# A change to a kernel

A Trainium2 kernel in raw Bass. Each change is traced through the code before it is run; then its result is given, and at the end why.

## The inputs

From the reference program:

~~~python
kernel_name = 'mk_macaron_d2_jaxref_r8_cc1d8a'
~~~

The reference program's inputs, by name, type and shape:

~~~text
L0_attn_in_features: float32 [8, 512, 128]
L0_attn_W_q: float32 [128, 128]
L0_attn_W_k: float32 [128, 128]
L0_attn_W_v: float32 [128, 128]
L0_attn_W_o: float32 [128, 128]
L0_ffn_router_w: float32 [128, 8]
L0_ffn_router_b: float32 [8]
L0_ffn_W1: float32 [8, 128, 512]
L0_ffn_b1: float32 [8, 512]
L0_ffn_W2: float32 [8, 512, 128]
L0_ffn_b2: float32 [8, 128]
L1_attn_rms_mix_w: float32 [128]
L1_attn_rms_ffn_w: float32 [128]
L1_attn_Wg: float32 [128, 128]
L1_attn_bg: float32 [128]
L1_attn_Wv: float32 [128, 128]
L1_attn_bv: float32 [128]
L1_attn_Wd: float32 [128, 128]
L1_attn_bd: float32 [128]
L1_attn_W_gate: float32 [384, 128]
L1_attn_W_up: float32 [384, 128]
L1_attn_W_out: float32 [128, 384]
L1_ffn_weight: float32 [128, 128]
L1_ffn_bias: float32 [128]
~~~

## The kernel

This version passes the check below. Parts that the changes do not touch are left out, as marked.

~~~python
from contextlib import ExitStack
import numpy as np
import concourse.bass as bass
from concourse import mybir
F32 = mybir.dt.float32
F32R = mybir.dt.float32r
BF16 = mybir.dt.bfloat16
U32 = mybir.dt.uint32
ALU = mybir.AluOpType
ACT = mybir.ActivationFunctionType
AX = mybir.AxisListType
NB = 8
S = 512
D = 128
NE = 8
# ... lines 16 to 18 left out
HH = 4
NG = NH // HH
SB = 256
ORDER = [(1, (0, 1)), (1, (2, 3, 4)), (1, (5, 6, 7)), (2, (0, 1, 2)), (2, (3, 4, 5)), (2, (6, 7))]
PHASES = len(ORDER)
USES = [(m, b) for m, batches in ORDER for b in batches]
UNIT = {x: q for q, x in enumerate(USES)}
class Phase:
    def __init__(self, f):
        self.units = len(ORDER[f][1])
        self.tiles, self.blocks = self.units * S // 128, (2 * self.units * S + NE * (SB - 1)) // SB
        self.unit, self.tile, self.block = 0, 0, 0
        if f:
            p = PHASE[f - 1]
            self.unit, self.tile, self.block = p.unit + p.units, p.tile + p.tiles, p.block + p.blocks
PHASE = []
for _f in range(PHASES):
    PHASE.append(Phase(_f))
OF_UNIT = [f for f in range(PHASES) for _ in range(PHASE[f].units)]
OF_TILE = [f for f in range(PHASES) for _ in range(PHASE[f].tiles)]
OF_BLOCK = [f for f in range(PHASES) for _ in range(PHASE[f].blocks)]
# ... lines 40 to 45 stand in the diff
TAILS = max(TAIL_LANE) + 1
def lane_before(b):
    return max([p for p in range(b) if TAIL_LANE[p] == TAIL_LANE[b]], default=-1)
WROW = 2048 + 2
WR = 4
PR = 10
SG = 4
YR = 5
QR = 3
NEG = -1.0e38
MAGIC = 1.5 * 2.0 ** 23
# ... lines 57 to 80 stand in the diff
    "mxa": ("D1.4 G1.1 D0.2 A1.6 D1.1 G1.1 A0.6 D2.2 D2.9 G1.4 P0.92 A0.6 P1.8 G1.6<3 D0.7<12,13", [(10, 11), (12, 14)], TAILS),
    "mxb": ("D1.4 G1.1 D0.2 A1.6 D1.1 G1.1 A0.6 D2.2 D2.9 G1.4 P0.92 A0.6 P1.8 G1.6<3 D0.7<12,13 S0.1+3",
           [(10, 11), (12, 14)], TAILS),
    "gated": ("D1.4 G1.1 D0.8 G1.1 A1.6<2 A1.2<3,4 P0.57 A0.6 P1 A0.69 P1<7 A0.69 P1<7 A0.69 D2.6 P0.57 D2.9 G1.1 A1.2 P0.57 "
           "A0.6 P1<20 A0.66 D0.72 P1<20 D0.72 P1<20 A0.66<25,26 D0.72 P1<20 D0.72 P1<20 A0.66<30,31 D0.72 P1<20 "
           "D0.72<34,37 P2.6 G1.4<16 D0.68<36,37",
           [(6, 7), (8, 9), (10, 11), (12, 13), (15, 16), (19, 20), (21, 23), (24, 25), (26, 28), (29, 30), (31, 33), (34,
            35), (36, 38)], TAILS),
}
SLACK = 0.1
def last_tile(f):
    return PHASE[f].tile + PHASE[f].tiles - 1
def last_block(f):
    return PHASE[f].block + PHASE[f].blocks - 1
def follows(stage, u, k):
    if stage == "sload":
        return [("split", u - SG, 2)]
    if stage == "split":
# ... lines 99 to 105 stand in the diff
    if stage == "route":
        if k == 0:
            return [("prep", PHASE[u].unit + j, 9) for j in range(PHASE[u].units)]
        return [("comb", last_tile(u - 2), 1)] if u >= 2 else []
    if stage == "scat":
        return [("route", OF_TILE[u], 1)]
    if stage == "wload":
        return [("route", OF_BLOCK[u], 1), ("res", 2 * (u - WR) + 1, 0), ("yout", u - WR, 0), ("split", NE - 1, 3)]
    if stage == "zin":
        return [[("scat", last_tile(OF_BLOCK[u]), 0), ("zin", u - 2, 1)], [("hid", 2 * (u - 2) + 1, 0)], [], []][k]
    if stage == "hid":
        return [[("zin", u // 2, 3), ("wload", u // 2, 0)], [("res", u - 4, 0)], []][k]
    if stage == "res":
        return [("hid", u, 2)] + ([("yout", u // 2 - 1, 0)] if u % 2 == 0 else [])
    if stage == "yout":
        return [[("res", 2 * u + 1, 0), ("yout", u - 2, 1)], [("yout", u - 2, 3)], [], []][k]
    if stage == "comb":
        return [("yout", last_block(OF_TILE[u]), 3), ("comb", u - YR, 1)] if k == 0 else []
    if stage == "proj":
        if k == 0:
            return [("comb", 4 * UNIT[1, u] + 3, 1), ("proj", u - 1, 5)]
        if k == 3:
            return [("proj", u - 1, 21)]
        return [("stack", NG * (u - 2) + 3, 0)] if k in (13, 21) else [("val", NG * (u - 2) + 3, 2)] if k == 23 else []
    if stage == "stack":
        return [("proj", u // NG, 21), ("scor", 5 * (u - QR) + 4, 0)]
    if stage == "maxi":
        return [("stack", u // 5, 0)] if k == 0 else [("mrow", u // 5 - 1, 0)]
    if stage == "mrow":
        return [[("maxi", 5 * u + 4, 2), ("mrow", u - 1, 1)], [("mrow", u - 1, 3)], [], []][k]
    if stage == "scor":
        ring = [("val", (u - PR // 2) // 5, (0, 0, 1, 1, 2)[(u - PR // 2) % 5])]
        return ring + [("mrow", u // 5, 3)] if k == 0 else ring if k < 3 else []
    if stage == "val":
        return [[("scor", 5 * u + 1, 4), ("val", u - 1, 3), ("proj", u // NG, 23)], [("scor", 5 * u + 3, 4)],
                [("scor", 5 * u + 4, 4)], [("val", u - 1, 4)] if u % NG else [("val", u - 1, 4), ("heads", u // NG - 1, 2)],
                [("heads", u // NG - 1, 0)], []][k]
    if stage == "heads":
        return [[("val", NG * u + 3, 5)], [], [], []][k]
    if stage == "mxa":
        if k == 3 and TAIL_LANE[u] >= 2:
            return [("val", NB * NG - 1, 2)]
        return [("comb", 4 * UNIT[2, u] + 3, 1), ("mxb", lane_before(u), 14)] if k == 0 else [("wquant", 0, 5)] if k == 12 else []
# ... lines 149 to 153 left out
def timetable():
    counts = {"sload": NE, "split": NE, "wquant": 1, "prep": 2 * NB, "route": PHASES, "scat": NTILE, "wload": NBLK,
              "zin": NBLK, "hid": 2 * NBLK, "res": 2 * NBLK, "yout": NBLK, "comb": NTILE, "proj": NB, "stack": NB * NG,
              "maxi": 5 * NB * NG, "mrow": NB * NG, "scor": 5 * NB * NG, "val": NB * NG, "heads": NB, "mxa": NB, "gated": NB,
              "mxb": NB}
    plan, queues = {}, {}
    for stage, (text, holds, lanes) in STAGES.items():
        steps = []
        for k, item in enumerate(text.split()):
            item, _, after = item.partition("<")
            share, _, late = item[1:].partition("+")
            steps.append((item[0], float(share), float(late or 0.12), [int(x) for x in after.split(",")] if after else [k - 1]))
# ... lines 166 to 170 left out
    before, after = {}, {}
    for (stage, _, _), queue in queues.items():
        for at, (u, k) in enumerate(queue):
# ... lines 174 to 180 left out
        x, seen = todo.pop()
# ... lines 182 to 187 left out
    done, free, bank_free, bank_of, rows = {}, dict.fromkeys("SPDAG", 0.0), dict.fromkeys(POOL_BANKS, 0.0), {}, []
    heads = dict.fromkeys(queues, 0)
    known = {}
    while heads:
        best = None
        for key, at in heads.items():
            stage, _, engine = key
            u, k = queues[key][at]
            if key not in known:
                if any(x not in done for x in before[stage, u, k]):
                    continue
                known[key] = max([done[x] for x in before[stage, u, k]], default=0.0)
# ... lines 200 to 206 left out
        assert best, ("stuck", [(key, queues[key][at]) for key, at in heads.items()])
        start, _, key, u, k = best
        stage, _, engine = key
        steps, holds, ends = plan[stage]
        free[engine] = start + steps[k][1]
        done[stage, u, k] = free[engine] + steps[k][2]
# ... lines 213 to 215 left out
        if k in ends:
            bank_free[bank_of[stage, u, ends[k][0]][ends[k][1]]] = done[stage, u, k]
        rows.append((start, stage, u, k, engine))
        del known[key]
        heads[key] += 1
        if heads[key] == len(queues[key]):
            del heads[key]
    rows.sort(key=lambda r: r[0])
    return rows, bank_of
class Flow:
    def __init__(self, sems, steps, lane_of=None):
        self.sems, self.steps, self.count = sems, {s: i for i, s in enumerate(steps.split())}, [0] * len(sems)
# ... lines 228 to 234 left out
    def step(self, u, name):
        lane, n = self.place(u, name)
        assert self.count[lane] == n, (name, u, self.count, n)
        self.count[lane] += 1
        return self.sems[lane], 1
    def at(self, u, name):
        lane, n = self.place(u, name)
        return self.sems[lane], n + 1
class Waits:
    def __init__(self, e):
        self.e, self.seen = e, {}
    def wait_ge(self, sem, n):
        if self.seen.get(id(sem), 0) < n:
            self.e.wait_ge(sem, n)
            self.seen[id(sem)] = n
def build(nc, a, out):
    ctx = ExitStack()
    with ctx:
        def sb(name, shape, dt=F32):
            return ctx.enter_context(nc.sbuf_tensor(name, shape, dt))
        def sem(name):
            return ctx.enter_context(nc.semaphore(name))
        def flow(name, steps, lanes=1, lane_of=None):
            return Flow([sem(f"{name}_{i}") for i in range(lanes)], steps, lane_of)
        def tail_flow(name, steps):
            return flow(name, steps, TAILS, TAIL_LANE)
        bank = [ctx.enter_context(nc.psum_tensor(f"bank{i}", [128, 512], F32)) for i in range(8)]
        y_bank, v_bank = bank[2], bank[5]
# ... lines 263 to 265 left out
        zin_b = [sb(f"zin{i}", [128, SB // 128, 128]) for i in range(2)]
        zh = [sb(f"zh{i}", [128, 2, SB], F32R) for i in range(2)]
        hhi = [sb(f"hhi{i}", [128, 2, SB], F32R) for i in range(4)]
        hlo = [sb(f"hlo{i}", [128, 2, SB], F32R) for i in range(4)]
        yb = [sb(f"yb{i}", [128, SB]) for i in range(2)]
        yt = [sb(f"yt{i}", [128, SB // 128, 128]) for i in range(2)]
        yg = [sb(f"yg{i}", [128, 2, 128]) for i in range(YR)]
        Qs = [sb(f"Qs{i}", [128, HH // 2, S], F32R) for i in range(QR)]
        Ks = [sb(f"Ks{i}", [128, HH // 2, S], F32R) for i in range(QR)]
        P = sb("P", [128, PR, S])
# ... lines 276 to 292 left out
        identb = sb("identb", [128, 128], BF16)
        mask = sb("mask", [128, 128], BF16)
        tri, ones = sb("tri", [128, 128], BF16), sb("ones", [128, 128], BF16)
# ... lines 296 to 299 left out
        go_on, bt = small[:, 65:65 + 8 * TILES], small[:, 193:193 + 2 * NE].rearrange("p (e c) -> p e c", e=NE)
        biasb = small[:, 233:361]
        hb3, mhalf, hbias = small[:, 361:364], small[:, 364:368], small[:, 368:496]
        one8 = small[:, 496:504]
        rwt, rwr, rw0 = sb("rwt", [D, NE]), sb("rwr", [D, NE]), sb("rw0", [D, NE])
        o1, o2, cb = sb("o1", [128, TILES, 8]), sb("o2", [128, TILES, 8]), sb("cb", [128, TILES, 8], BF16)
        gate = sb("gate", [128, NB, 2, 4])
        rt = sb("rt", [128, 5, 8 * TILES])
        rs = sb("rs", [128, 24 + KB + 2 * TILES + 8 * EB])
        rk = sb("rk", [128, KB, 8])
        pos = sb("pos", [128, 2, 2, TILES], U32)
        ei = sb("ei", [128, 2, KB], U32)
        sm_a, sm_m = sb("sm_a", [128, 44]), sb("sm_m", [128, 104])
        sm_p, sm_f = [sb(f"sm_p{i}", [128, 144]) for i in range(2)], [sb(f"sm_f{i}", [128, 112]) for i in range(TAILS)]
        ix = [sb(f"ix{i}", [128, 4, 8], U32) for i in range(2)]
        qd = nc.dram_tensor("q_scratch", [2, NH, 32, S], F32, kind="Internal").ap()
        kd = nc.dram_tensor("k_scratch", [2, NH, 32, S], F32, kind="Internal").ap()
# ... lines 317 to 323 stand in the diff
        s_slot = [sem("s_slot0"), sem("s_slot1")]
        l_wt = [sem(f"l_wt{n}") for n in range(WR)]
        l_zin = [sem("l_zin0"), sem("l_zin1")]
        s_y = [sem("s_y0"), sem("s_y1")]
        l_yg = [sem(f"l_yg{n}") for n in range(YR)]
        s_qk = [sem("s_qk0"), sem("s_qk1")]
        l_stack = [sem(f"l_stack{n}") for n in range(QR)]
        l_row = [sem("l_row0"), sem("l_row1")]
        s_out = sem("s_out")
        d_init, p_init = flow("d_init", "identb rw half mask tri bank keys"), flow("p_init", "zero clear")
        p_split, a_split, d_split = flow("p_split", "w"), flow("a_split", "hi"), flow("d_split", "lo")
        t_prep = flow("t_prep", "z logits", 2)
        a_prep = flow("a_prep", "z zt e", 2)
        d_prep = flow("d_prep", "bn agg eps nm max dd ix fx den rec g1 g2 o1 o2 c", 2)
        p_prep = flow("p_prep", "rs", 2)
        t_route = flow("t_route", "n")
        d_route = flow("d_route", "t i c n e s b b2 p m1 p1 m2 p2 pos k k2 k3 ei")
        t_zin, a_zin, d_zin = flow("t_zin", "z"), flow("a_zin", "hi"), flow("d_zin", "lo")
        t_hid, a_hid, d_hid = flow("t_hid", "h"), flow("a_hid", "hi"), flow("d_hid", "lo")
        t_res, a_yout, t_yout = flow("t_res", "y"), flow("a_yout", "y t"), flow("t_yout", "t")
        d_comb = flow("d_comb", "y1 y2")
        t_proj = flow("t_proj", "z q0 q1 k0 k1 v")
        a_proj = flow("a_proj", "z zt qh kh")
        d_proj = flow("d_proj", "bn agg eps nm qc qs ql kc ks kl v")
        p_proj = flow("p_proj", "rs q k")
        t_max, d_max = flow("t_max", "s"), flow("d_max", "m0 m1")
        t_row, d_row, a_row = flow("t_row", "t"), flow("d_row", "m hi lo"), flow("a_row", "m")
        t_sc, a_sc, p_sc = flow("t_sc", "s"), flow("a_sc", "e0 e1"), flow("p_sc", "m0 m1")
        t_val, a_val, d_val = flow("t_val", "p0 p1 p2 t"), flow("a_val", "o"), flow("d_val", "rc h")
        t_head, a_head, d_head = flow("t_head", "h o"), flow("a_head", "h"), flow("d_head", "x")
        t_wq, a_wq = flow("t_wq", "w"), flow("a_wq", "abs w")
        d_wq = flow("d_wq", "am sc rc u p e r1 r2 r3 mn r o")
# ... lines 356 to 366 left out
        def blocks(ap):
            return ap.rearrange("p (j c) -> p j c", c=128)
        def shared(stage, u, k, i=0):
            return bank[bank_of[stage, u, k][i]][:, :]
        def follow(engine, stages):
            live = {}
            for _, stage, u, k, by in rows:
                if by == engine:
                    if (stage, u) not in live:
                        live[stage, u] = stages[stage](u)
                    next(live[stage, u])
            assert all(next(part, None) is None for part in live.values())
        def stat_views(sm_):
            st = sm_[:, 0:24].rearrange("p (j c) -> p j c", c=6)
            mv = sm_[:, 24:32].rearrange("p (j c) -> p j c", c=2)
            return st, mv, sm_[:, 32:36], sm_[:, 36:40], sm_[:, 40:44]
        M = sm_m[:, 40:56].rearrange("p (j h) -> p j h", j=4)
# ... lines 384 to 389 stand in the diff
                w.wait_ge(l_x[b], 16)
            else:
                w.wait_ge(*d_head.at(b, "x"))
        def slots_written(w, f):
            w.wait_ge(s_slot[f % 2], 32 * sum(PHASE[g].tiles for g in range(f % 2, f + 1, 2)))
        def pieces(e_):
            return e_[:, 0:2048].rearrange("p (a h c) -> p a h c", a=2, h=2)
        def last_row(n):
            return flat((tb[1][2], tb[1][3], tb[1][4], tb[0][4])[n % SG])
        def sync_program(e):
            w = Waits(e)
            def begin():
                e.dma_start(xs[:, 0, :, :], a["x"][0]).then_inc(l_x[0], 16)
                e.dma_start(ident[:, :], a["ident"]).then_inc(l_first, 16)
                e.dma_start(small[:, 0:361], a["small"]).then_inc(l_first, 16)
                e.dma_start(rw0[:, :], a["rwt"]).then_inc(l_first, 16)
                e.dma_start(rwr[:, :], a["rwr"]).then_inc(l_first, 16)
                e.dma_start(xs[:, 1, :, :], a["x"][1]).then_inc(l_x[1], 16)
# ... lines 408 to 420 stand in the diff
                e.dma_start(wqk[:, :, :], a["wqk"]).then_inc(l_att, 16)
                e.dma_start(wv[:, :], a["wv"]).then_inc(l_att, 16)
                e.dma_start(rot[:, :, :], a["rot"]).then_inc(l_att, 16)
                e.dma_start(wo[:, :], a["wo"]).then_inc(l_att, 16)
                e.dma_start(wg3[:, :, :], a["wg3"]).then_inc(l_late, 16)
                e.dma_start(wga[:, :], a["wga"]).then_inc(l_late, 16)
                e.dma_start(wup[:, :], a["wup"]).then_inc(l_late, 16)
                e.dma_start(wout[:, :, :], a["wout"]).then_inc(l_late, 16)
            def sload(n):
                if n >= SG:
# ... lines 431 to 438 stand in the diff
                e.dma_start(wd[128 * n:128 * n + 128, 0:2048], wt[n % WR][:, 0:2048].bitcast(F32)).then_inc(s_w[n % WR], 16)
                yield
# ... lines 441 to 447 stand in the diff
                e.dma_start(zin_b[u % 2][:, :, :], zd[f % 2][SB * k:SB * k + SB].rearrange("(p j) d -> p j d", p=128)
                            ).then_inc(l_zin[u % 2], 16)
                yield
            def yout(u):
                f = OF_BLOCK[u]
                k = u - PHASE[f].block
                w.wait_ge(*a_yout.at(u, "t"))
                e.dma_start(yd[f % 2][SB * k:SB * k + SB].rearrange("(p j) d -> p j d", p=128), yt[u % 2][:, :, :]
                            ).then_inc(s_y[u % 2], 16)
                yield
            def wload(u):
                f = OF_BLOCK[u]
                k = u - PHASE[f].block
                w.wait_ge(*d_route.at(f, "ei"))
                if u == 0:
                    w.wait_ge(s_bias, 16)
                    for n in range(WR):
                        w.wait_ge(s_w[n], 16 * (NE // WR))
# ... lines 466 to 468 left out
                row = e.value_load(ei[0:1, f % 2, k:k + 1], min_val=0, max_val=128 * (NE - 1))
                e.dma_start(wt[u % WR][:, :].bitcast(F32), wd[bass.DynSlice(row, 128), :]).then_inc(l_wt[u % WR], 16)
                yield
            def proj(b):
                par = b % 2
                for i, dst in enumerate((qd, kd)):
                    if b >= 2:
                        for n in range(NG * (b - 2), NG * (b - 1)):
                            w.wait_ge(l_stack[n % QR], 64 * (n // QR + 1))
                    w.wait_ge(*a_proj.at(b, ("qh", "kh")[i]))
                    w.wait_ge(*d_proj.at(b, ("ql", "kl")[i]))
                    for r in range(4):
                        low = (r // 2, r % 2)[i]
                        e.dma_start(dst[par, :, 8 * r:8 * r + 8, :], (ab[3], ab[0])[low][:, :]).then_inc(s_qk[par], 16)
                    yield
            def stack(n):
                b, g = divmod(n, NG)
                q_, k_ = Qs[n % QR], Ks[n % QR]
                w.wait_ge(s_qk[b % 2], 128 * (b // 2 + 1))
                w.wait_ge(*d_init.at(0, "keys"))
                if n >= QR:
                    w.wait_ge(*t_sc.at(5 * (n - QR) + 4, "s"))
                for s_ in range(2):
                    for dst, src in ((k_, kd), (q_, qd)):
                        e.dma_start(dst[64 * s_:64 * s_ + 32, :, :].bitcast(F32),
                                    src[b % 2, HH * g + s_:HH * g + HH:2].rearrange("p r t -> r p t")
                                    ).then_inc(l_stack[n % QR], 16)
                yield
            def mrow(n):
                q_ = Qs[n % QR]
                w.wait_ge(*a_row.at(n, "m"))
                w.wait_ge(l_stack[n % QR], 64 * (n // QR + 1))
                for h in range(HH):
                    p0 = 64 * (h % 2) + 32
                    e.dma_start(q_[p0:p0 + 2, h // 2, :].bitcast(F32), mr[2 * h:2 * h + 2, :].bitcast(F32)).then_inc(l_row[n % 2], 16)
                yield
            def mxb(b):
# ... lines 506 to 509 left out
            follow("S", {"sload": sload, "split": split, "wload": wload, "zin": zin, "yout": yout, "proj": proj, "stack": stack, "mrow": mrow,
# ... lines 511 to 513 left out
        def tensor_program(e):
# ... lines 515 to 518 left out
            def take(stage, u, k, *readers):
# ... lines 520 to 523 left out
                return bank[bk][:, :]
# ... lines 525 to 528 left out
            def prep(q):
                z, lane = zb[:, q % ZR, :, :], q % 2
                w.wait_ge(l_first, 64)
                w.wait_ge(*a_prep.at(q, "z"))
                w.wait_ge(*p_init.at(0, "zero"))
                turn(take("prep", q, 4, a_prep.at(q, "zt")), z).then_inc(*t_prep.step(q, "z"))
                yield
                o = take("prep", q, 6, d_prep.at(q, "ix"))
# ... lines 537 to 542 left out
            def route(f):
                o = take("route", f, 0, d_route.at(f, "p"))
                T = PHASE[f].tiles
                for q in range(PHASE[f].unit, PHASE[f].unit + PHASE[f].units):
                    w.wait_ge(*d_prep.at(q, "c"))
                w.wait_ge(*d_init.at(0, "tri"))
                c = cb[:, 0:T, :].rearrange("p j e -> p (j e)")
                mm(o[:, 0:8 * T], tri[:, :], c, True, False, skip_group_check=True)
                mm(o[:, 8 * T:16 * T], ones[:, :], c, False, True, skip_group_check=True).then_inc(*t_route.step(f, "n"))
                yield
            def zin(u):
                o = take("zin", u, 1, d_zin.at(u, "lo"))
# ... lines 555 to 570 left out
            def res(s):
# ... lines 572 to 576 left out
                o = y_bank[:, 0:SB]
# ... lines 578 to 586 left out
            def yout(u):
                o = take("yout", u, 1, a_yout.at(u, "t"))
# ... lines 589 to 591 left out
            def proj(b):
                z = ab[1][:, :]
                w.wait_ge(*a_proj.at(b, "z"))
                turn(take("proj", b, 4, a_proj.at(b, "zt")), blocks(ab[0][:, :])).then_inc(*t_proj.step(b, "z"))
                yield
                w.wait_ge(l_att, 64)
                for i, (k, name, reader) in enumerate(((6, "q0", "qc"), (8, "q1", "qs"), (14, "k0", "kc"), (16, "k1", "ks"))):
                    o = take("proj", b, k, d_proj.at(b, reader))
# ... lines 600 to 602 left out
                o = take("proj", b, 22, d_proj.at(b, "v"))
# ... lines 604 to 608 left out
            def pair(lhs, h, n, cols):
                return lhs[n % QR][64 * (h % 2):64 * (h % 2) + 34, h // 2, cols]
            def maxi(i):
                n, k = divmod(i, 5)
                take("maxi", i, 0, d_max.at(i, "m0"), d_max.at(i, "m1"))
                w.wait_ge(l_stack[n % QR], 64 * (n // QR + 1))
                w.wait_ge(*d_init.at(0, "mask"))
                def scores(a_, qb, col, start):
                    for s_ in range(2):
                        o, h, width, at = shared("maxi", i, 0, s_), 2 * a_ + s_, 128 * (qb + 1), (64 * s_, 0)
                        lhs, rhs = pair(Qs, h, n, slice(qb * 128, (qb + 1) * 128))[0:32], pair(Ks, h, n, slice(0, width))[0:32]
# ... lines 620 to 624 left out
                def diags(*cols):
                    for s_ in range(2):
                        for col in cols:
                            t = mm(shared("maxi", i, 0, s_)[:, col:col + 128], identb[:, :], mask[:, :], False, True,
# ... lines 629 to 644 left out
            def mrow(n):
                o = take("mrow", n, 1, a_row.at(n, "m"))
# ... lines 647 to 651 left out
            def scor(i):
# ... lines 653 to 655 left out
                def scores(a_, j, col, start):
                    for s_ in range(2):
                        o, h, at = shared("scor", i, 0, s_), 2 * a_ + s_, (64 * s_, 0)
                        lhs, rhs = pair(Ks, h, n, slice(j * 128, (j + 1) * 128)), pair(Qs, h, n, slice(j * 128, S))
# ... lines 660 to 676 left out
            def val(n):
# ... lines 678 to 684 left out
                w.wait_ge(*d_init.at(0, "bank"))
                w.wait_ge(*p_init.at(0, "clear"))
# ... lines 687 to 704 left out
                turn(o, blocks(ob[:, :])).then_inc(*t_val.step(n, "t"))
                yield
            def heads(b):
                o = take("heads", b, 0, a_head.at(b, "h"))
# ... lines 709 to 711 left out
                o = take("heads", b, 2, d_head.at(b, "x"))
# ... lines 713 to 738 left out
            def gated(b):
# ... lines 740 to 745 left out
                w.wait_ge(l_late, 64)
# ... lines 747 to 776 left out
            follow("P", {"prep": prep, "route": route, "zin": zin, "hid": hid, "res": res, "yout": yout, "proj": proj,
                         "maxi": maxi, "mrow": mrow, "scor": scor, "val": val, "heads": heads, "wquant": wquant,
                         "mxa": mx(0), "mxb": mx(1), "gated": gated})
        def vector_program(e):
            w = Waits(e)
            def begin():
                w.wait_ge(l_first, 64)
                e.memset(mhalf, -0.5)
                e.memset(one8, 1.0)
                e.memset(rt[:, 0, :], 0.0)
                e.tensor_scalar(hb3, b3, 0.5, None, ALU.mult)
                e.tensor_scalar(hbias, biasb, 0.5, None, ALU.mult)
                e.tensor_copy(identb[:, :], ident[:, :]).then_inc(*d_init.step(0, "identb"))
                e.tensor_tensor(rwt[:, :], rw0[:, :], rwr[:, :], ALU.subtract).then_inc(*d_init.step(0, "rw"))
                e.memset(ones[:, :], 1.0).then_inc(*d_init.step(0, "half"))
            def later():
                w.wait_ge(l_const, 48)
# ... lines 794 to 803 stand in the diff
                    t = e.bn_stats(st[:, j, :], src[:, j, :])
                t.then_inc(*f.step(u, names[0]))
                w.wait_ge(*f.at(u, names[0]))
                for j in range(4):
                    t = e.bn_aggr(mv[:, j, :], st[:, j, :])
                t.then_inc(*f.step(u, names[1]))
            def shift(sm_, f, u):
                _, mv, ve, _, _ = stat_views(sm_)
                w.wait_ge(*f.at(u, "agg"))
                e.tensor_scalar(ve, mv[:, :, 1], 1e-5, None, ALU.add).then_inc(*f.step(u, "eps"))
            def minus(sm_, f, p, u):
                _, mv, _, rs_, nm = stat_views(sm_)
                w.wait_ge(*p.at(u, "rs"))
                e.scalar_tensor_tensor(out=nm, in0=mv[:, :, 0], scalar=-1.0, in1=rs_, op0=ALU.mult, op1=ALU.mult
                                       ).then_inc(*f.step(u, "nm"))
            def split(n):
                hi, lo = (pieces(wt[n % WR])[:, :, h, :] for h in range(2))
                w.wait_ge(*a_split.at(n, "hi"))
                e.tensor_tensor(lo, P[:, 2 * (n % SG):2 * (n % SG) + 2, :], hi.bitcast(F32), ALU.subtract
                                ).then_inc(*d_split.step(n, "lo"))
                yield
            def prep(q):
                f, sm_, ix_ = d_prep, sm_p[q % 2], ix[q % 2]
                b, fq = USES[q][1], OF_UNIT[q]
                tiles = slice(4 * (q - PHASE[fq].unit), 4 * (q - PHASE[fq].unit) + 4)
                lg = shared("prep", q, 6)[:, 0:32]
# ... lines 830 to 871 left out
            def route(f):
                g, o, T = d_route, shared("route", f, 0), PHASE[f].tiles
# ... lines 874 to 888 left out
                w.wait_ge(*d_init.at(0, "half"))
# ... lines 890 to 892 left out
                                     slots.unsqueeze(1).to_broadcast([128, 8, EB]), ALU.is_gt), "c")
                then(e.tensor_reduce(n_, c4, AX.X, ALU.add), "n")
                then(e.tensor_tensor_scan(ends, one8, n_, 0.0, ALU.mult, ALU.add), "e")
                then(e.tensor_tensor(start, ends, n_, ALU.subtract), "s")
                then(e.scalar_tensor_tensor(out=by_e(base), in0=start.unsqueeze(2).to_broadcast([128, 8, T]),
                                            scalar=float(SB), in1=by_e(inc), op0=ALU.mult, op1=ALU.add), "b")
                then(e.tensor_tensor(by_e(base), by_e(base), by_e(tot), ALU.subtract), "b2")
                then(e.tensor_tensor(by_j(ps), by_j(o[:, 0:8 * T]), by_e(base).rearrange("p e j -> p j e"), ALU.add), "p")
                for k, oh in ((1, o1), (2, o2)):
                    then(e.tensor_tensor(by_j(m_), oh[:, 0:T, :], by_j(ps), ALU.mult), f"m{k}")
                    then(e.tensor_reduce(pf[:, k - 1, :], by_j(m_), AX.X, ALU.add), f"p{k}")
                then(e.tensor_copy(pos[:, f % 2, :, 0:T], pf), "pos")
                then(e.tensor_tensor(rk[:, :, :], ends.unsqueeze(1).to_broadcast([128, KB, 8]),
                                     kth.unsqueeze(2).to_broadcast([128, KB, 8]), ALU.is_le), "k")
# ... lines 907 to 912 stand in the diff
                w.wait_ge(*a_zin.at(u, "hi"))
                e.tensor_tensor(z[:, 1, :], shared("zin", u, 1)[:, 0:SB], z[:, 0, :].bitcast(F32), ALU.subtract
                                ).then_inc(*d_zin.step(u, "lo"))
                yield
            def hid(s):
                w.wait_ge(*a_hid.at(s, "hi"))
                if s >= 4:
                    w.wait_ge(*t_res.at(s - 4, "y"))
                e.scalar_tensor_tensor(out=hlo[s % 4][:, :, :].rearrange("p c t -> p (c t)"), in0=shared("hid", s, 0), scalar=0.0,
                                       in1=hhi[s % 4][:, :, :].rearrange("p c t -> p (c t)").bitcast(F32), op0=ALU.max,
                                       op1=ALU.subtract).then_inc(*d_hid.step(s, "lo"))
                yield
            def comb(t):
                q, j = divmod(t, 4)
                m, b = USES[q]
# ... lines 928 to 937 left out
            def proj(b):
# ... lines 939 to 949 left out
                w.wait_ge(l_att, 64)
                for i, c in enumerate("qk"):
# ... lines 952 to 954 left out
                    e.tensor_tensor(ta, shared("proj", b, (6, 14)[i]), rot[:, 0, :], ALU.mult).then_inc(*f.step(b, c + "c"))
# ... lines 956 to 960 left out
                    e.tensor_tensor(zt, shared("proj", b, (8, 16)[i]), rot[:, 1, :], ALU.mult).then_inc(*f.step(b, c + "s"))
# ... lines 962 to 966 left out
                w.wait_ge(*p_init.at(0, "clear"))
                if b >= 2:
                    w.wait_ge(*t_val.at(NG * (b - 2) + 3, "p2"))
                e.tensor_copy(Va[par][:, :, :, 0:8], shared("proj", b, 22).rearrange("p (j h d) -> p j h d", j=4, h=NH)
                              ).then_inc(*f.step(b, "v"))
                yield
            def maxi(i):
# ... lines 974 to 977 left out
                for s_ in range(2):
                    e.tensor_reduce(bn_m[:, k, s_, :], blocks(shared("maxi", i, 0, s_)), AX.X, ALU.max
                                    ).then_inc(*d_max.step(i, f"m{s_}"))
                    yield
            def mrow(n):
# ... lines 983 to 1012 left out
            def heads(b):
# ... lines 1014 to 1016 left out
                e.tensor_tensor(x, x, blocks(shared("heads", b, 2)), ALU.add).then_inc(*d_head.step(b, "x"))
# ... lines 1018 to 1040 left out
            def wquant(_):
# ... lines 1042 to 1044 left out
                w.wait_ge(l_const, 48)
# ... lines 1046 to 1056 left out
            def mx(v):
                def run(b):
# ... lines 1059 to 1079 left out
                    e.scalar_tensor_tensor(out=x, in0=blocks(shared(("mxa", "mxb")[v], b, 12)), scalar=0.5, in1=x, op0=ALU.mult,
# ... lines 1081 to 1083 left out
            def gated(b):
# ... lines 1085 to 1109 left out
                e.scalar_tensor_tensor(out=T[0][:, :, :], in0=blocks(shared("gated", b, 15)), scalar=0.5, in1=T[0][:, :, :],
# ... lines 1111 to 1136 left out
                e.tensor_tensor(x, x, blocks(shared("gated", b, 36)), ALU.add).then_inc(*f.step(b, "x"))
# ... lines 1138 to 1140 left out
            follow("D", {"split": split, "prep": prep, "route": route, "zin": zin, "hid": hid, "comb": comb, "proj": proj,
                         "maxi": maxi, "mrow": mrow, "val": val, "heads": heads, "wquant": wquant, "mxa": mx(0), "mxb": mx(1),
                         "gated": gated})
        def scalar_program(e):
# ... lines 1145 to 1150 left out
            def split(n):
# ... lines 1152 to 1154 left out
                e.activation(pieces(wt[n % WR])[:, :, 0, :], P[:, 2 * (n % SG):2 * (n % SG) + 2, :], ACT.Copy
                             ).then_inc(*a_split.step(n, "hi"))
                yield
            def prep(q):
                f, sm_, lane, b = a_prep, sm_p[q % 2], q % 2, USES[q][1]
# ... lines 1160 to 1168 left out
                e.activation(pb[lane][:, :], shared("prep", q, 4), ACT.Copy).then_inc(*f.step(q, "zt"))
# ... lines 1170 to 1173 left out
            def zin(u):
# ... lines 1175 to 1177 left out
                e.activation(zh[u % 2][:, 0, :], shared("zin", u, 1)[:, 0:SB], ACT.Copy).then_inc(*a_zin.step(u, "hi"))
# ... lines 1179 to 1186 left out
            def yout(u):
# ... lines 1188 to 1190 left out
                e.activation(yb[u % 2][:, :], y_bank[:, 0:SB], ACT.Identity, bias=wt[u % WR][:, 2048:2049].bitcast(F32)
# ... lines 1192 to 1196 left out
                e.activation(flat(yt[u % 2]), shared("yout", u, 1)[:, 0:SB], ACT.Copy).then_inc(*a_yout.step(u, "t"))
                yield
            def proj(b):
# ... lines 1200 to 1203 left out
                norm(blocks(ab[0][:, :]), xs[:, b, :, :], sm_a).then_inc(*a_proj.step(b, "z"))
# ... lines 1205 to 1208 left out
                e.activation(ab[1][:, :], shared("proj", b, 4), ACT.Copy).then_inc(*a_proj.step(b, "zt"))
                yield
                for c in "qk":
                    w.wait_ge(*p_proj.at(b, c))
                    if c == "k":
                        w.wait_ge(s_qk[b % 2], 128 * (b // 2) + 64)
                    e.activation(ab[3][:, :].bitcast(F32R), ab[2][:, :], ACT.Copy).then_inc(*a_proj.step(b, c + "h"))
                    yield
            def mrow(n):
                w.wait_ge(*t_row.at(n, "t"))
                if n:
                    w.wait_ge(l_row[(n - 1) % 2], 64 * ((n - 1) // 2 + 1))
                e.activation(mr[:, :], shared("mrow", n, 1)[0:2 * HH, :], ACT.Copy).then_inc(*a_row.step(n, "m"))
                yield
            def scor(i):
                w.wait_ge(*t_sc.at(i, "s"))
                if i >= PR // 2:
# ... lines 1226 to 1232 stand in the diff
                    yield
            def val(n):
                w.wait_ge(*t_val.at(n, "p2"))
                if n:
                    w.wait_ge(*t_val.at(n - 1, "t"))
                if n and n % NG == 0:
                    w.wait_ge(*t_head.at(n // NG - 1, "o"))
                e.activation(ob[:, :], v_bank[:, :], ACT.Copy).then_inc(*a_val.step(n, "o"))
                yield
            def heads(b):
                w.wait_ge(*t_head.at(b, "h"))
                w.wait_ge(*t_val.at(NG * b + 3, "t"))
                e.activation(ob[:, :], shared("heads", b, 0), ACT.Copy).then_inc(*a_head.step(b, "h"))
                yield
# ... lines 1247 to 1311 left out
            w.wait_ge(l_first, 64)
            w.wait_ge(*d_init.at(0, "half"))
            follow("A", {"split": split, "prep": prep, "zin": zin, "hid": hid, "yout": yout, "proj": proj, "mrow": mrow,
                         "scor": scor, "val": val, "heads": heads, "wquant": wquant, "mxa": mx(0), "mxb": mx(1), "gated": gated})
        def gpsimd_program(e):
            w = Waits(e)
            def root(sm_):
                _, _, ve, rs_, _ = stat_views(sm_)
                return e.tensor_tensor(rs_, ve, mhalf, ALU.pow)
            def prep(q):
                w.wait_ge(*d_prep.at(q, "eps"))
                root(sm_p[q % 2]).then_inc(*p_prep.step(q, "rs"))
                yield
            def split(n):
                raw = P[:, 2 * (n % SG), :]
                w.wait_ge(l_raw[n % SG], 32 * (n // SG + 1))
                e.tensor_tensor(raw, raw, last_row(n), ALU.subtract).then_inc(*p_split.step(n, "w"))
                yield
            def scat(t):
# ... lines 1331 to 1337 stand in the diff
                yield
            def comb(t):
                f = OF_TILE[t]
                i = t - PHASE[f].tile
                for n in range(2):
                    w.wait_ge(s_y[n], 16 * ((last_block(f) + 2 - n) // 2))
                if t >= YR:
                    w.wait_ge(*d_comb.at(t - YR, "y2"))
                for k in range(2):
                    e.indirect_dma_start(yg[t % YR][:, k, :], None, yd[f % 2][0:SB * PHASE[f].blocks],
                                         bass.IndirectOffsetOnAxis(ap=pos[:, f % 2, k, i:i + 1], axis=0)).then_inc(l_yg[t % YR], 16)
                yield
            def proj(b):
                w.wait_ge(*d_proj.at(b, "eps"))
# ... lines 1352 to 1357 left out
            def scor(i):
                step = (0, 0, 384, 384, 256)[i % 5]
                for s_ in range(2):
                    p = P[:, (2 * i + s_) % PR, :]
                    w.wait_ge(*a_sc.at(i, f"e{s_}"))
                    if step:
                        v, pattern = blocks(p)[:, 0:step // 128 + 1:step // 128, :], [[0, 2], [1, 128]]
                    else:
                        v, pattern = p[:, 0:128], [[1, 128]]
                    e.affine_select(out=v, in_=v, compare_op=ALU.is_ge, fill=0.0, base=0, channel_multiplier=-1, pattern=pattern
# ... lines 1368 to 1393 left out
                yield
                w.wait_ge(*d_ga.at(b, "t3"))
                e.tensor_tensor(sm_[:, 48:52], sm_[:, 44:48], mhalf, ALU.pow).then_inc(*f.step(b, "rs2"))
                yield
                w.wait_ge(*d_ga.at(b, "t6"))
                w.wait_ge(*a_ga.at(b, "n"))
                e.tensor_tensor(sm_[:, 48:52], sm_[:, 44:48], mhalf, ALU.pow).then_inc(*f.step(b, "rs3"))
                yield
                w.wait_ge(*d_ga.at(b, "z2"))
                e.tensor_tensor(x, x, T[0][:, :, :], ALU.add).then_inc(*f.step(b, "x"))
                yield
            e.memset(zb[:, :, :, D - 1:D], 1.0)
            e.memset(zeros, 0.0).then_inc(*p_init.step(0, "zero"))
            for i in range(2):
                e.memset(Va[i][:, :, :, 9:16], 0.0)
                t = e.memset(Va[i][:, :, :, 8:9], 1.0)
            t.then_inc(*p_init.step(0, "clear"))
            w.wait_ge(*d_init.at(0, "half"))
            follow("G", {"prep": prep, "split": split, "scat": scat, "comb": comb, "proj": proj, "scor": scor,
                         "mxa": mx(0), "mxb": mx(1), "gated": gated})
        zeros = P[:, 8:10, :].rearrange("p a (j d) -> p (a j) d", d=128)
        block = ctx.enter_context(nc.Block())
        @block.sync
        def _(e):
            sync_program(e)
        @block.tensor
        def _(e):
            tensor_program(e)
        @block.vector
        def _(e):
            vector_program(e)
        @block.scalar
        def _(e):
            scalar_program(e)
# ... lines 1428 to 1430 left out
def constants():
# ... lines 1432 to 1436 left out
    rot = np.zeros((128, 2, S), np.float32)
# ... lines 1438 to 1443 left out
    mask = np.where(k > q, np.float32(NEG), np.float32(0.0)).astype(np.float32)
    tri = (q < k).astype(np.float32)
    return rot, ident, mask, tri
def kernel(**inputs):
# ... lines 1448 to 1451 left out
    rot, ident, mask, tri = constants()
    swap = np.arange(128) ^ 1
    Wq, Wk = g["L0_attn_W_q"], g["L0_attn_W_k"]
    small = np.zeros((128, 361), np.float32)
# ... lines 1456 to 1461 left out
    small[:, 45:45 + EB] = SB * np.arange(EB)[None, :]
# ... lines 1463 to 1465 left out
    small[:, 193:193 + 2 * NE:2] = g["L0_ffn_b2"].T
# ... lines 1467 to 1472 left out
    w2 = g["L0_ffn_W2"].reshape(NE, NC, 128, D).transpose(0, 2, 1, 3).reshape(NE, 128, 512)
    arrays = {
        "x": g["L0_attn_in_features"].reshape(NB, 4, 128, D).transpose(0, 2, 1, 3),
        "wqk": np.stack([Wq.T, Wq[swap].T, Wk.T, Wk[swap].T], 1),
# ... lines 1477 to 1481 left out
        "w12": np.stack([w1, w2], 2),
        "wg3": np.stack([g["L1_attn_Wg"].T, g["L1_attn_Wv"].T, g["L1_attn_Wd"].T], 1),
# ... lines 1484 to 1487 left out
        "small": small, "rot": rot, "ident": ident, "mask": mask, "tri": tri,
# ... lines 1489 to 1497 left out
~~~

## The check

Each version is built for the chip and then run in the instruction-level simulator with its race detector on. The run must end, and the outputs must be finite and agree with the reference within bounds. A version can fail by a data race, a semaphore race, a deadlock, NaN or inf, wrong values, a read of memory that it has not written, or a refusal by the build. The simulator fills memory that was never written with NaN and refuses most reads of bytes that still belong to an earlier tile.

## Change 1, to the kernel above

~~~diff
--- before.py
+++ after.py
@@ -40,6 +40,10 @@
 NBLK, NTILE = len(OF_BLOCK), len(OF_TILE)
 TILES, KB = max(p.tiles for p in PHASE), max(p.blocks for p in PHASE)
 SLOTS = KB * SB
+def pieces_of(f, start, end):
+    return [(f, i, min(1024, end - i)) for i in range(start, end, 1024)]
+FIRST_FILL = pieces_of(0, 0, PHASE[0].blocks * SB)
+LATER_FILL = pieces_of(0, PHASE[0].blocks * SB, SLOTS) + pieces_of(1, 0, SLOTS)
 EB = -(-TILES * 128 // SB)
 ZR = 5
 TAIL_LANE = (0, 1, 0, 2, 3, 1, 0, 2)
@@ -57,24 +61,24 @@
 SCALE = 8.0 ** -0.5
 POOL_BANKS = (0, 1, 3, 4, 6, 7)
 STAGES = {
-    "sload": ("S0.1+7", [], 1),
-    "split": ("G1.4 A1 D1.2 S0.1+8", [], 1),
+    "sload": ("S1.9+4", [], 1),
+    "split": ("G1.35 A1.1 D1.25 S2.6+4", [], 1),
     "wquant": ("D0.85 A0.2 D1.4 D1.3 P0.34 A0.25", [(4, 5)], 1),
     "prep": ("D1.3 G1.1 D0.15 A1.6 P0.57 A0.5 P0.8 D1.4 A0.2 D1.2", [(4, 5), (6, 7)], 2),
     "route": ("P0.23 D4.8", [(0, 1)], 1),
-    "scat": ("G2.1+3", [], 1),
-    "wload": ("S0.3+7", [], 1),
-    "zin": ("S0.1+3 P0.32 A0.38 D0.4", [(1, 3)], 1),
+    "scat": ("G2.55+2.5", [], 1),
+    "wload": ("S2.6+4", [], 1),
+    "zin": ("S0.5+2.7 P0.32 A0.38 D0.4", [(1, 3)], 1),
     "hid": ("P0.94 A0.58 D0.66", [(0, 2)], 1),
     "res": ("P0.92", [], 1),
-    "yout": ("A0.45 P0.32 A0.38 S0.1+3.5", [(1, 2)], 1),
-    "comb": ("G2.1+2.5 D0.75", [], 1),
-    "proj": ("D1.4 G1.1 D0.15 A1.6 P0.57 A0.55 P1 D0.62 P1<5 D0.62 G1.2 A0.58 D0.62 S0.4+8 P1<5 D0.62 P1<5 D0.62 G1.2 A0.58 "
-           "D0.62 S0.4+8 P1.1<5 D0.62",
+    "yout": ("A0.45 P0.32 A0.38 S0.5+3.2", [(1, 2)], 1),
+    "comb": ("G2.5+2.5 D0.75", [], 1),
+    "proj": ("D1.4 G1.1 D0.15 A1.6 P0.57 A0.55 P1 D0.62 P1<5 D0.62 G1.2 A0.58 D0.62 S3.2+4 P1<5 D0.62 P1<5 D0.62 G1.2 A0.58 "
+           "D0.62 S3.2+4 P1.1<5 D0.62",
            [(4, 5), (6, 7), (8, 9), (14, 15), (16, 17), (22, 23)], 1),
-    "stack": ("S0.4+4.5", [], 1),
+    "stack": ("S1.8+3.5", [], 1),
     "maxi": ("P0.86 D0.64 D0.64", [(0, 1, 2)], 1),
-    "mrow": ("D0.85 P0.57 A0.55 S0.4+3.5", [(1, 2)], 1),
+    "mrow": ("D0.85 P0.57 A0.55 S1.8+2.4", [(1, 2)], 1),
     "scor": ("P0.75 A0.57 A0.57 G0.4<1 G0.4<2", [(0, 1, 2)], 1),
     "val": ("P1 P1.1 P0.57 A0.57 P0.57 D0.55", [(4, 5)], 1),
     "heads": ("P0.52 A0.57 P1 D0.65", [(0, 1), (2, 3)], 1),
@@ -99,7 +103,7 @@
         return [("sload", u, 0)] if k == 0 else [("split", u - WR, 3)] if k == 1 else []
     if stage == "prep":
         if k == 0:
-            return [("prep", u - 2, 9)] + ([("heads", USES[u][1], 3)] if USES[u][0] == 2 else [])
+            return [("prep", u - 2, 9)] + ([("heads", USES[u][1], 3)] if USES[u][0] == 2 else [("sload", NE - 1, 0)] if u > 1 else [])
         if k == 3:
             return [("scat", last_tile(OF_UNIT[u - ZR]), 0)] if u >= ZR else []
         return [("route", OF_UNIT[u] - 1, 1)] if k == 9 else []
@@ -317,7 +321,8 @@
         wd = nc.dram_tensor("w_scratch", [NE * 128, WROW], F32, kind="Internal").ap()
         zd = [nc.dram_tensor(f"z_scratch{i}", [SLOTS, D], F32, kind="Internal").ap() for i in range(2)]
         yd = [nc.dram_tensor(f"y_scratch{i}", [SLOTS, D], F32, kind="Internal").ap() for i in range(2)]
-        l_first, l_const, l_att, l_late, l_zero = (sem(n) for n in ("l_first", "l_const", "l_att", "l_late", "l_zero"))
+        l_first, l_const, l_att, l_late, l_zero0, l_zero = (sem(n) for n in ("l_first", "l_const", "l_att", "l_late", "l_zero0",
+                                                                               "l_zero"))
         l_x = [sem(f"l_x{b}") for b in range(NB)]
         l_raw = [sem(f"l_raw{n}") for n in range(SG)]
         s_w, s_bias = [sem(f"s_w{n}") for n in range(WR)], sem("s_bias")
@@ -384,6 +389,11 @@
         bn_m = sm_m[:, 0:40].rearrange("p (k s c) -> p k s c", s=2, c=4)
         M2 = sm_m[:, 56:88].rearrange("p (j h c) -> p j h c", j=4, h=HH)
         rc = sm_m[:, 88:104].rearrange("p (j h) -> p j h", j=4)
+        def filled(w, f):
+            if f:
+                w.wait_ge(l_zero, 16 * len(LATER_FILL))
+            else:
+                w.wait_ge(l_zero0, 16 * len(FIRST_FILL))
         def x_ready(w, q):
             m, b = USES[q]
             if m == 1:
@@ -408,13 +418,12 @@
                 e.dma_start(flat(tb[1][0])[:, 0:128], a["tri"]).then_inc(l_const, 16)
                 e.dma_start(flat(tb[1][1])[:, 0:128], a["mask"]).then_inc(l_const, 16)
                 e.dma_start(flat(tb[0][1])[:, 0:128], a["wt"]).then_inc(l_const, 16)
-                w.wait_ge(*p_init.at(0, "zero"))
-                for f in range(2):
-                    for i in range(0, SLOTS, 1024):
-                        n = min(1024, SLOTS - i)
-                        e.dma_start(zd[f][i:i + n].rearrange("(p j) d -> p j d", p=128), zeros[:, 0:n // 128, :]).then_inc(l_zero, 16)
                 w.wait_ge(l_first, 64)
                 e.dma_start(wd[:, 2048:WROW].rearrange("(e p) c -> p e c", p=128), bt).then_inc(s_bias, 16)
+            def fill(parts, done):
+                w.wait_ge(*p_init.at(0, "zero"))
+                for f, i, n in parts:
+                    e.dma_start(zd[f][i:i + n].rearrange("(p j) d -> p j d", p=128), zeros[:, 0:n // 128, :]).then_inc(done, 16)
             def later():
                 for b in range(2, NB):
                     e.dma_start(xs[:, b, :, :], a["x"][b]).then_inc(l_x[b], 16)
@@ -431,8 +440,11 @@
                     w.wait_ge(*d_split.at(n - SG, "lo"))
                 e.dma_start(P[:, 2 * (n % SG):2 * (n % SG) + 2, :], a["w12"][n]).then_inc(l_raw[n % SG], 16)
                 e.dma_start(last_row(n), a["wr"][n]).then_inc(l_raw[n % SG], 16)
-                if n == 3:
+                if n == SG - 1:
+                    fill(FIRST_FILL, l_zero0)
+                if n == NE - 1:
                     later()
+                    fill(LATER_FILL, l_zero)
                 yield
             def split(n):
                 w.wait_ge(*d_split.at(n, "lo"))
@@ -441,7 +453,7 @@
             def zin(u):
                 f = OF_BLOCK[u]
                 k = u - PHASE[f].block
-                w.wait_ge(l_zero, 160)
+                filled(w, f)
                 slots_written(w, f)
                 if u >= 2:
                     w.wait_ge(*t_zin.at(u - 2, "z"))
@@ -794,10 +806,6 @@
                 e.tensor_copy(mask[:, :], tb[1][1][:, 0, :]).then_inc(*d_init.step(0, "mask"))
                 e.tensor_copy(tri[:, :], tb[1][0][:, 0, :]).then_inc(*d_init.step(0, "tri"))
                 e.memset(v_bank[:, :], 0.0).then_inc(*d_init.step(0, "bank"))
-                for i in range(QR):
-                    e.memset(Ks[i][32:34, :, :].bitcast(F32), 1.0)
-                    t = e.memset(Ks[i][96:98, :, :].bitcast(F32), 1.0)
-                t.then_inc(*d_init.step(0, "keys"))
             def stats(src, sm_, f, u, names):
                 st, mv, ve, _, _ = stat_views(sm_)
                 for j in range(4):
@@ -907,6 +915,11 @@
                 then(e.tensor_reduce(fl, rk[:, :, :], AX.X, ALU.add), "k2")
                 then(e.tensor_scalar(fl, fl, 7.0, 128.0, ALU.min, ALU.mult), "k3")
                 e.tensor_scalar(ei[:, f % 2, :], fl, part, None, ALU.add).then_inc(*g.step(f, "ei"))
+                if f == 0:
+                    for i in range(QR):
+                        e.memset(Ks[i][32:34, :, :].bitcast(F32), 1.0)
+                        t = e.memset(Ks[i][96:98, :, :].bitcast(F32), 1.0)
+                    t.then_inc(*d_init.step(0, "keys"))
                 yield
             def zin(u):
                 z = zh[u % 2]
@@ -1226,7 +1239,8 @@
                     w.wait_ge(*t_val.at((i - PR // 2) // 5, ("p0", "p0", "p1", "p1", "p2")[(i - PR // 2) % 5]))
                 else:
                     w.wait_ge(*d_split.at(NE - 1, "lo"))
-                    w.wait_ge(l_zero, 160)
+                    filled(w, 0)
+                    filled(w, 1)
                 for s_ in range(2):
                     e.activation(P[:, (2 * i + s_) % PR, :], shared("scor", i, 0, s_), ACT.Exp, scale=SCALE
                                  ).then_inc(*a_sc.step(i, f"e{s_}"))
@@ -1331,7 +1345,7 @@
                 f = OF_TILE[t]
                 i, q = t - PHASE[f].tile, t // 4
                 w.wait_ge(*d_route.at(f, "pos"))
-                w.wait_ge(l_zero, 160)
+                filled(w, f)
                 for k in range(2):
                     e.indirect_dma_start(zd[f % 2], bass.IndirectOffsetOnAxis(ap=pos[:, f % 2, k, i:i + 1], axis=0),
                                          zb[:, q % ZR, i % 4, :], None).then_inc(s_slot[f % 2], 16)
~~~

### Trace

1. The hunks in order.
 - (a) Adds `pieces_of`, `FIRST_FILL` and `LATER_FILL`, which split the zero fills of `zd[0]` and `zd[1]`.
 - (b) `STAGES` costs change, which reorders every engine queue and reassigns `bank_of` over banks 0, 1, 3, 4, 6, 7.
 - (c) `follows("prep")` gains `("sload", NE - 1, 0)` for u > 1, m = 1.
 - (d) Adds semaphore `l_zero0`.
 - (e) Adds helper `filled(w, f)`.
 - (f) In sync, the fill leaves `begin` and becomes `fill(parts, done)`.
 - (g) `sload`: first fill at n = 3; `later()` and second fill at n = 7.
 - (h) `zin` on sync waits `filled(w, f)`.
 - (i) The `Ks` memsets and the "keys" step move from vector `later` to `route(0)`.
 - (j) `scor` on scalar waits both fills.
 - (k) `scat` waits `filled(w, f)`.

2. Fill arithmetic. Phase units are 2, 3, 3, 3, 3, 2.
 Phase 0 has (2048 + 2040) // 256 = 15 blocks. A three-unit phase has (3072 + 2040) // 256 = 19, so KB = 19 and SLOTS = 4864.
 The old loop made 5 pieces per tensor, 10 in all, which matches the old 160.
 `FIRST_FILL` covers 0 to 3840 in 1024, 1024, 1024, 768: 4 pieces, target 64.
 `LATER_FILL` is (0, 3840, 1024) plus five pieces of `zd[1]` ending with 768 at 4096: 6 pieces, target 96.
 All sizes divide by 128, and `zeros[:, 0:n // 128, :]` takes at most 8 of 8 rows. All 9728 rows are written once.

3. Semaphore values. Each fill is called once, at n = 3 and n = 7. The waits `16 * len(FIRST_FILL)` = 64 and `16 * len(LATER_FILL)` = 96 are the full totals, so no partial set of DMA increments can satisfy them. The Trainium skill's DMA page says only the full increment means the data has landed, and both waits ask for that.

4. Does phase 0 read a row that the first fill missed? `zin` reads `zd[0][SB*k:SB*k+SB]` with k from 0 to 14, so the last row is 3839. It waits `l_zero0 >= 64` and then `slots_written`. Scatter positions lie in whole expert blocks; their sum is at most 4088 and a multiple of 256, so at most 3840. Nothing in phase 0 goes past the first fill.

5. Phases 1 to 5. f = 1 uses `zd[1]`, wholly inside the later fill. f = 2 uses `zd[0]` up to row 4863, needing both fills. `filled(w, 2)` waits only `l_zero`, but GpSimd and sync each already passed `l_zero0` in their phase 0 `scat` and `zin` on the same in-order stream. f = 4 is the same as f = 2. Closed.

6. Can the later piece at rows 3840 to 4863 of `zd[0]` collide with phase 0 scatters? The scatter's destination is written `zd[f % 2]`, the whole tensor, and it waits only `l_zero0`. The later fill is issued by sync after sload 7, and no printed wait orders its completion against those scatters. By row addresses they are disjoint: scatters stay below 3840 (step 4) and the fill starts at 3840. A checker that charges an indirect write with its whole declared destination would see a write-write overlap.
 The unchanged code issues two scatters per tile, k = 0 and 1, with no wait between them, onto the same whole tensor. They share the GpSimd queue, which the skill does not count as ordering. That favours address-level treatment without proving it for two different queues. This stays a residual risk.

7. The zero source `P[:, 8:10, :]`. `sload` writes slots 2*(n%4) to 2*(n%4)+1, so 0 to 7 only. The first writer of slots 8 and 9 after the memset is `scor` i = 4. For i < 5 it waits `filled(w, 0)` and `filled(w, 1)`, meaning all ten DMAs reading the zeros have finished. GpSimd writes those slots only after `a_sc`. The memset itself is waited by `w.wait_ge(*p_init.at(0, "zero"))` inside `fill`. Closed.

8. Does the later issue of loads starve anyone into a cycle? `begin` still loads x[0], x[1], the first constants and `l_const`. Phase 0 uses batches 0 and 1 only. `prep(2)` needs x[2], now issued after sload 7. sload 7 waits `d_split.at(3, "lo")`, which needs GpSimd, scalar and vector work on split 3 and no prep.
 The new edge places `prep` for u > 1 after sload 7 in the plan, hence after split 3 in each of those engines' queues. The edge chain sload 7 <- split 3 <- sload 3 never returns to prep. `(USES[u][0] == 2)` units take the `heads` edge instead, long after. The precedence of the conditional lists is right: `u > 1` guards the else arm, giving [] for 0 and 1.

9. Other consumers of the moved loads: tensor `proj` and vector `proj` wait `l_att` 64 and tensor `gated` waits `l_late` 64. `proj` follows `comb` of its unit, which follows `yout` and `wload`; `wload` follows split 7, which follows sload 7. So these waits sit after issue. The printed part of `wquant` waits `l_const`, still in `begin`.

10. Phase 1 waits on `l_zero`. `scat` with f = 1 follows route 1, which needs prep 2, which follows sload 7. Sync `zin(15)` follows those scats. So sync has already issued the second fill before stopping for it. `scor` is later still. No cycle.

11. Moved key memsets. `d_init` steps are "identb rw half mask tri bank keys", and `step` asserts the count. Tensor `route(0)` waits `d_init` "tri" and vector `route(0)` consumes its result, so vector `later`, which does mask, tri and bank in sequence, must precede that point. Its call is in omitted lines, but any other placement could not progress. At the new place the count is 6 and "keys" makes it 7.
 `f == 0` runs once. `stack` waits "keys" before loading K rows 0:32 and 64:96, and the matmuls wait for `l_stack`. The rows 32:34 and 96:98 are therefore written before `pair(...)` reads 34 rows. Starts 32 and 96 are unchanged. Only the last memset increments, as before; the earlier ones are on the vector engine's strict FIFO with the same drain behaviour, and no vector instruction reads them.

12. `ei` is signalled before these memsets, so `wload` is not held by them. They touch only `Ks`, disjoint from `ei` and `rk`.

13. Timetable costs. Token counts, engines and `<` dependencies are unchanged: `proj` keeps P at 4, 6, 8, 14, 16, 22 and its holds match. Bank choice may change, but readers use `shared(...)` from the same `bank_of`, and `take` receives the reader steps. Its body is omitted. `wload` still waits `s_w` for all WR slots on u == 0 before reusing `wt`. A reorder exposing a missing wait is possible but no printed pair shows one.

14. `l_zero0` adds one semaphore and no SBUF bytes. The printed groups and flows come to roughly a hundred, below the 256 on the core, of which some are reserved.

15. Weighing. Counts, coverage, source lifetime and progress all close. The riskiest new access is the `zd[0]` tail fill beside phase 0 scatters; the line that closes it is `FIRST_FILL = pieces_of(0, 0, PHASE[0].blocks * SB)`, whose bound 3840 is above every phase 0 slot. If the detector uses declared extents, the failure would be a data race; otherwise the forecast is a pass.

Verdict before the run: it passes the check (chance of passing: 73 in 100).

### Result

The version passed the check. It also gave the right result on a Trainium2 chip.

## Why change 1 passed

A near version failed with a data race:

~~~text
RaceCondition: Serialization hazard (Pool instruction with Q7 core 2 writing SBUF partitions 32-47 then Pool instruction with Q7 core 0 writing SBUF partitions 32-47): the earlier instruction is Pool instruction #10 and engine Pool is only synchronized with Pool instructions through #4 when the current instruction issues; two Q7 cores both reading, or both writing, the same 16 SBUF partitions at the same time can corrupt data and hang the Pool engine (seen on trn2 hardware). Make the Pool engine wait for the earlier instruction's completion before it issues the current one.
Earlier instruction:
[cut]
~~~

From that version to this one:

~~~diff
--- before.py
+++ after.py
@@ -336,5 +336,5 @@
         l_row = [sem("l_row0"), sem("l_row1")]
         s_out = sem("s_out")
-        d_init, p_init = flow("d_init", "identb rw half mask tri bank"), flow("p_init", "zero clear keys")
+        d_init, p_init = flow("d_init", "identb rw half mask tri bank keys"), flow("p_init", "zero clear")
         p_split, a_split, d_split = flow("p_split", "w"), flow("a_split", "hi"), flow("d_split", "lo")
         t_prep = flow("t_prep", "z logits", 2)
@@ -498,5 +498,5 @@
                 q_, k_ = Qs[n % QR], Ks[n % QR]
                 w.wait_ge(s_qk[b % 2], 128 * (b // 2 + 1))
-                w.wait_ge(*p_init.at(0, "keys"))
+                w.wait_ge(*d_init.at(0, "keys"))
                 if n >= QR:
                     w.wait_ge(*t_sc.at(5 * (n - QR) + 4, "s"))
@@ -916,4 +916,9 @@
                 then(e.tensor_scalar(fl, fl, 7.0, 128.0, ALU.min, ALU.mult), "k3")
                 e.tensor_scalar(ei[:, f % 2, :], fl, part, None, ALU.add).then_inc(*g.step(f, "ei"))
+                if f == 0:
+                    for i in range(QR):
+                        e.memset(Ks[i][32:34, :, :].bitcast(F32), 1.0)
+                        t = e.memset(Ks[i][96:98, :, :].bitcast(F32), 1.0)
+                    t.then_inc(*d_init.step(0, "keys"))
                 yield
             def zin(u):
@@ -1418,8 +1423,4 @@
                 t = e.memset(Va[i][:, :, :, 8:9], 1.0)
             t.then_inc(*p_init.step(0, "clear"))
-            for i in range(QR):
-                e.memset(Ks[i][32:34, :, :].bitcast(F32), 1.0)
-                t = e.memset(Ks[i][96:98, :, :].bitcast(F32), 1.0)
-            t.then_inc(*p_init.step(0, "keys"))
             w.wait_ge(*d_init.at(0, "half"))
             follow("G", {"prep": prep, "split": split, "scat": scat, "comb": comb, "proj": proj, "scor": scor,
~~~

The deciding rule comes from the message: two Pool Q7 cores must not both write the same 16 SBUF partitions at once. Cores are counted from an operand's start partition, so full-height Pool writes reach partitions 32-47 through core 2. A memset of `Ks[i][32:34, :, :]` reaches them through core 0.

The near version put the `Ks` memsets on Pool, directly after the full-height `Va` memsets, with no wait between. The message says Pool was synchronized only through #4 when the later instruction issued, while #10 was still unordered. The likely pair is a `Va` memset and then the first `Ks[i][32:34, :, :]` memset. Different bytes do not help, because the conflict is over partitions. The message says the hazard was seen on trn2 hardware.

This version runs the same memsets in the vector program's `route`, under `if f == 0:`, so no Q7 core takes part. The last one increments `d_init` "keys". It is the seventh step, after "bank", and `stack` waits `d_init.at(0, "keys")` before its loads and before the matmuls that use the rows.

The fills also hold. Phase 0 ends at row 3840, where `FIRST_FILL` ends, with target 64. `LATER_FILL` has 6 pieces and target 96. `scor` waits for both before it overwrites `zeros`.

The trace in hindsight. The forecast was right. Steps 2 to 5 decided the fills, steps 7, 8 and 10 the zero source and progress, and step 11 the moved memsets. Step 11 followed "keys" by count and reader, but did not weigh that the engine matters: rows starting at 32 are safe on the vector engine and collided on Pool in the near version. The result settles step 6 for the checker and this run: the tail fill from row 3840 beside phase 0 scatters raised no race. Step 11's order of `later` before `route(0)`, step 13's `take` and bank assignment, and step 9's `wquant` rested partly on left-out lines; step 14's semaphore total was an estimate.

To carry over. When small memsets that start at a nonzero partition move between engines, check whether they land on Pool next to unwaited Pool instructions with another start partition. Different Q7 cores may then write the same 16 partitions even though the bytes differ.
